# A change to a kernel

A Trainium2 kernel in raw Bass. Each change is traced through the code before it is run; then its result is given, and at the end why.

## The inputs

From the reference program:

~~~python
kernel_name = 'mk_adj_resnorm_d2_adj_r2_a0db2c'
~~~

The reference program's inputs, by name, type and shape:

~~~text
x: float32 [2048, 512]
adj: float32 [2048, 2048]
L1_gnn_W_seq: float32 [512, 512]
L1_gnn_a1: float32 [32]
L1_gnn_a2: float32 [32]
L1_gnn_W_out: float32 [512, 512]
L1_gnn_b_out: float32 [512]
~~~

## The kernel

This version passes the check below. Parts that the changes do not touch are left out, as marked.

~~~python
import concourse.bass as bass
from concourse import mybir
from contextlib import ExitStack
F32 = mybir.dt.float32
F32R = mybir.dt.float32r
I32 = mybir.dt.int32
U32 = mybir.dt.uint32
ALU = mybir.AluOpType
ACT = mybir.ActivationFunctionType
AX = mybir.AxisListType
RMAX = bass.bass_isa.ReduceOp.max
P = 128
N = 2048
D = 512
NB = N // P
CT = D // P
H = 16
DH = D // H
ROW = D + H
TOP = 8
SLOTS = TOP - 1
NARROW = 4
ALPHA = 0.2
MASK = -65500.0
FAR = 110.0
EPS = 1e-5
def pairs(eng, body, peeled=1):
    for b in range(2 * peeled):
        body(b, b % 2)
    with eng.Fori(peeled, NB // 2 - 1) as g:
        body(g * 2, 0)
        body(g * 2 + 1, 1)
    body(NB - 2, 0)
    body(NB - 1, 1)
def exists(b):
    return not isinstance(b, int) or 0 <= b < NB
class Chain:
    def __init__(self, eng, sem, done):
        self.eng, self.sem, self.done = eng, sem, done
    def __call__(self, step):
        step.then_inc(self.sem, 1)
        self.done = self.done + 1
        self.eng.wait_ge(self.sem, self.done)
def graph_kernel(nc, x, adj, w_seq, a1, a2, w_out, b_out, out):
    with ExitStack() as ctx:
        base = nc.sbuf_base + (-nc.sbuf_base) % 64
        K = 1024
        def at(name, offset, shape, dtype=F32):
            return nc.alloc_sbuf_tensor_at(name, shape, dtype, offset=base + offset)
        def psum(name, shape):
            return ctx.enter_context(nc.psum_tensor(name, shape, F32))
        def sem(name):
            return ctx.enter_context(nc.semaphore(name))
        v_hi = at("v_hi", 0, [P, NB, D], F32R)
        v_lo = at("v_lo", 32 * K, [P, NB, D], F32R)
        w_part = [at("w_hi", 0, [P, CT, D], F32R), at("w_lo", 8 * K, [P, CT, D], F32R)]
        wo_part = [at("wo_hi", 16 * K, [P, CT, D], F32R), at("wo_lo", 24 * K, [P, CT, D], F32R)]
        x1 = at("x1", 32 * K, [P, NB, D])
        w_raw = at("w_raw", 48 * K, [P, CT, D])
        wo_raw = at("wo_raw", 56 * K, [P, CT, D])
# ... lines 61 to 67 stand in the diff
        small = 144 * K
        a1b = at("a1b", small, [P, D])
        a2b = at("a2b", small + 2 * K, [P, D])
        bob = at("bob", small + 4 * K, [P, D])
        score_products = [at(f"score_products{i}", small + (6 + 2 * i) * K, [P, D]) for i in range(2)]
        table_tile = [at(f"table_tile{u}", small + 10 * K + u * 2112, [P, ROW]) for u in range(2)]
# ... lines 74 to 83 stand in the diff
        dense_s2 = at("dense_s2", 160 * K, [P, N])
        dense_score = at("dense_score", 168 * K, [P, N])
# ... lines 86 to 88 left out
        x_tile = [at(f"x_tile{u}", (192 + 2 * u) * K, [P, D]) for u in range(2)]
        x_norm = [at(f"x_norm{u}", (196 + 2 * u) * K, [P, D]) for u in range(2)]
        t_hi = at("t_hi", 200 * K, [P, CT, P], F32R)
        t_lo = at("t_lo", 202 * K, [P, CT, P], F32R)
        ident = at("ident", 204 * K, [P, P])
        s1 = at("s1", 204 * K + 512, [P, NB, H])
        tail = [205 * K + 512]
        def little(name, shape, dtype=F32):
            size = 4
            for s in shape[1:]:
                size *= s
            tail[0] += size + -size % 32
            return at(name, tail[0] - size - -size % 32, shape, dtype)
        ones = little("ones", [P, 1])
        row_sum = little("row_sum", [P, NB])
        deg = little("deg", [P, NB])
        deg_pos = little("deg_pos", [P, NB])
        neg_half = little("neg_half", [P, NB])
# ... lines 107 to 112 stand in the diff
        s2_range = little("s2_range", [P, 2 * H])
        s2_all = little("s2_all", [P, 2 * H])
        far = little("far", [P, 2])
        needs = little("needs", [P, 1 + NB])
        needs_all = little("needs_all", [P, 1 + NB])
        flags = little("flags", [P, 1 + NB], I32)
        block_val = little("block_val", [P, TOP])
        block_idx = little("block_idx", [P, TOP], U32)
        smax = little("smax", [P, H])
        ssum = little("ssum", [P, H])
        col = little("col", [P, 4])
        ps_t = psum("ps_t", [P, NB, P])
        ps_y = psum("ps_y", [P, 2, D])
# ... lines 126 to 138 left out
        x_in = [sem(f"x_in{i}") for i in range(4)]
# ... lines 140 to 147 left out
        dinv_ready = sem("dinv_ready")
        vhi_ready = sem("vhi_ready")
        v_ready = sem("v_ready")
        rows_in = [sem(f"rows_in{u}") for u in range(2)]
# ... lines 152 to 158 stand in the diff
        zt_step = sem("zt_step")
        zt_ready = sem("zt_ready")
        zhi_ready = sem("zhi_ready")
        z_ready = sem("z_ready")
        small_in = sem("small_in")
        w_in = sem("w_in")
        whi_ready = sem("whi_ready")
# ... lines 166 to 172 stand in the diff
        x1_ready = sem("x1_ready")
        x1_kept = sem("x1_kept")
# ... lines 175 to 181 left out
        tab_ready = sem("tab_ready")
        tab_out = [sem(f"tab_out{u}") for u in range(2)]
        top_step = sem("top_step")
        top_done = sem("top_done")
        top_kept = sem("top_kept")
        range_ready = sem("range_ready")
        range_all = sem("range_all")
        far_step = sem("far_step")
        needs_ready = sem("needs_ready")
        needs_reduced = sem("needs_reduced")
# ... lines 192 to 197 stand in the diff
                self.idx_ready = sem(name + "idx_ready")
                self.got = [sem(name + f"got{u}") for u in range(2)]
# ... lines 200 to 203 left out
                self.turned = sem(name + "turned")
                self.hi_ready = sem(name + "hi_ready")
# ... lines 206 to 214 stand in the diff
        near = Path("near_")
        full = Path("full_")
# ... lines 217 to 230 left out
        def _(sp):
            for q in range(4):
                sp.dma_start(stage[q][:], adj_b[q]).then_inc(first_in[q], 16)
            with sp.Fori(1, NB // 4) as g:
                for q in range(4):
                    sp.wait_ge(col_added, g * 4 + (q - 3))
                    sp.wait_ge(row_summed, g * 4 + (q - 3))
                    sp.dma_start(stage[q][:], adj_b[g * 4 + q]).then_inc(first_in[q], 16)
            def load_rows(n, b, u):
                sp.dma_start(stage[u][:], adj_b[b]).then_inc(rows_in[u], 16)
            def load_cols(b, u):
                sp.dma_start(stage[2 + u][:].rearrange("p (k i) -> p k i", i=P), adj_c[b]).then_inc(cols_in[u], 16)
            x_parts = x.rearrange("(b p) d -> p b d", p=P)
            for u in range(2):
# ... lines 245 to 255 stand in the diff
                if isinstance(b, int) and b + 2 >= NB:
                    load_rows(b + 2, b + 2 - NB, u)
                else:
                    load_rows(b + 2, b + 2, u)
                    sp.wait_ge(lo_ready, b + 1)
                    load_cols(b + 2, u)
            pairs(sp, first)
            sp.wait_ge(z_ready, NB)
            for u in range(2):
                sp.dma_start(x_tile[u][:], x_b[u]).then_inc(xt_in[u], 16)
            sp.dma_start(w_raw[:], w_v).then_inc(w_in, 16)
            sp.dma_start(wo_raw[:], wo_v).then_inc(w_in, 16)
            for vec, tile in ((a1, a1b), (a2, a2b)):
                sp.dma_start(tile[:].rearrange("p (h d) -> p h d", d=DH),
                             vec.rearrange("(a b d) -> a b d", a=1, b=1).to_broadcast([P, H, DH])).then_inc(small_in, 16)
            sp.dma_start(bob[:], row_of(b_out)).then_inc(small_in, 16)
            def store_table(b, u):
                sp.wait_ge(tab_ready, b + 1)
                sp.dma_start(table_b[b], table_tile[u][:]).then_inc(tab_out[u], 16)
            def second(b, u):
                if not isinstance(b, int) or b + 2 < NB:
                    sp.wait_ge(turned, b + (NB + 1))
                    apart(sp)
                    sp.wait_ge(top_done, b + 1)
                    load_rows(b + 2 + NB, b + 2, u)
                if not isinstance(b, int) or 1 <= b < NB - 1:
                    sp.wait_ge(x1_ready, b)
                    sp.dma_start(x_tile[1 - u][:], x_b[b + 1]).then_inc(xt_in[1 - u], 16)
# ... lines 284 to 290 left out
            def store_out(path):
                def store(b, u):
                    sp.wait_ge(path.out_ready, b + 1)
                    sp.dma_start(out_b[b], x_norm[u][:]).then_inc(path.out_done[u], 16)
                pairs(sp, store)
                for u in range(2):
                    sp.wait_ge(path.out_done[u], 16 * NB // 2)
# ... lines 298 to 301 left out
            with sp.Else():
                with nc.allow_non_contiguous_dma(reason="neighbour scores by head, once"):
                    sp.dma_start(s2_rows.rearrange("h (j o) -> h j o", o=1),
                                 table[:, D:ROW].rearrange("j (h o) -> h j o", o=1)).then_inc(s2_turned, 16)
                sp.wait_ge(s2_turned, 16)
                with sp.Fori(0, H) as h:
# ... lines 308 to 310 left out
                    with sp.Fori(0, NB) as b:
                        sp.wait_ge(dense_block, h * NB + b + 1)
                        sp.dma_start(stage[0][:], adj_b[b]).then_inc(block_in, 16)
                store_out(full)
            sp.nop()
        @block.gpsimd
# ... lines 317 to 322 stand in the diff
                                    pattern=[[-1, P]], channel_multiplier=1).then_inc(consts, 1)
            pool.wait_ge(deg_ready, 1)
            nc.gpsimd.tensor_tensor(deg_pow[:], deg_pos[:], neg_half[:], ALU.pow).then_inc(pow_ready, 1)
            def inv_std(ready, done, b, u):
                pool.wait_ge(ready, b + 1)
                nc.gpsimd.tensor_tensor(rstd[u][:], var_eps[u][:], neg_half[:, 0:1], ALU.pow).then_inc(done, 1)
            def second(b, u):
                if exists(b - 1):
                    inv_std(var_ready, rstd_ready, b - 1, 1 - u)
                    products(b - 1, 1 - u)
            def products(b, u):
                pool.wait_ge(seq_copied, b + 1)
                if exists(b - 1):
                    pool.wait_ge(tab_ready, b)
                else:
                    pool.wait_ge(small_in, 16 * 3)
# ... lines 339 to 353 stand in the diff
            with pool.If(dense == 0):
                def gather(b, u):
                    pool.wait_ge(near.idx_ready, b + 1)
# ... lines 357 to 360 left out
                    with pool.If(wide == 0):
                        fetch(NARROW - 1, u, 16 * (SLOTS - NARROW + 1))
                    with pool.Else():
                        for k in range(NARROW - 1, SLOTS):
                            fetch(k, u, 16)
                def fetch(k, u, add):
                    nc.gpsimd.indirect_dma_start(
                        out=rows_got[u][:, k, :], out_offset=None, in_=table,
                        in_offset=bass.IndirectOffsetOnAxis(ap=gather_idx[u][:, k:k + 1], axis=0),
                        bounds_check=N - 1, oob_is_err=False).then_inc(near.got[u], add)
                def step(b, u):
# ... lines 372 to 389 stand in the diff
            def sum_rows(b, q, loaded):
                act.wait_ge(first_in[q], loaded)
                if not isinstance(b, int) or b > 0:
                    act.wait_ge(row_summed, b)
                nc.scalar.activation(ps_t[:].rearrange("p k i -> p (k i)"), stage[q][:], ACT.Copy,
                                     accum_out=row_sum[:, bass.ds(b, 1)]).then_inc(row_summed, 1)
            for q in range(4):
                sum_rows(q, q, 16)
# ... lines 398 to 413 stand in the diff
                    act.wait_ge(prod2_done, b - 1)
                else:
                    act.wait_ge(prod1_done, NB - 1 + b)
                nc.scalar.copy(m_hi[u][:], ps_t[:]).then_inc(hi_ready, 1)
# ... lines 418 to 424 stand in the diff
                else:
                    lead_a(0, 0)
                if exists(b - 1):
                    lead_z(b - 1, 1 - u)
            pairs(act, first)
            lead_z(NB - 1, 1)
            def keep(b, u):
                act.wait_ge(x1_turned, b + 1)
                if exists(b - 1):
                    act.wait_ge(seq_done, b)
# ... lines 435 to 441 stand in the diff
                nc.scalar.copy(table_tile[u][:, 0:D], ps_q[:]).then_inc(seq_copied, 1)
            def second(b, u):
                if exists(b + 1):
                    lead_a(b + 1, 1 - u)
                if not exists(b - 1):
                    act.wait_ge(w_in, 32)
                    nc.scalar.copy(w_part[0][:], w_raw[:]).then_inc(whi_ready, 1)
# ... lines 449 to 464 stand in the diff
                def exp_slots(b):
                    act.wait_ge(near.shifted, b + 1)
                    nc.scalar.activation(scores[1][:], scores[0][:], ACT.Exp).then_inc(near.exp_ready, 1)
                def step(b, u):
                    exp_slots(b)
                    if exists(b - 1):
# ... lines 471 to 480 stand in the diff
                    nc.scalar.activation(dense_tmp[:], dense_score[:], ACT.Exp, bias=col[:, 1:2],
                                         accum_out=col[:, 2:3]).then_inc(dense_exp, 1)
                    act.wait_ge(dense_turned, t + 1)
                    nc.scalar.copy(dense_pT[:], ps_t[:]).then_inc(dense_copied, 1)
                def step(b, u):
# ... lines 486 to 496 stand in the diff
                dve.wait_ge(first_in[q], loaded)
                dve.wait_ge(col_added, b)
                nc.vector.tensor_tensor(col_partial[:], col_partial[:], stage[q][:], ALU.add).then_inc(col_added, 1)
            for q in range(1, 4):
                add_block(q, q, 16)
            with dve.Fori(1, NB // 4) as g:
# ... lines 503 to 505 left out
            dve.wait_ge(col_summed, 1)
            step = Chain(dve, deg_step, 0)
# ... lines 508 to 530 stand in the diff
            def take_z(b, u):
                step = Chain(dve, zt_step, b)
                step(nc.vector.tensor_tensor(x_tile[u][:], v_hi[:, b, :].bitcast(F32), v_lo[:, b, :].bitcast(F32), ALU.add))
                dve.wait_ge(prod1_done, b + 1)
                nc.vector.scalar_tensor_tensor(out=x_norm[u][:], in0=ps_y[:, u, :], scalar=0.5, in1=x_tile[u][:],
                                               op0=ALU.mult, op1=ALU.add).then_inc(zt_ready, 1)
# ... lines 537 to 544 stand in the diff
                    rest_s(b + 1, 1 - u)
                else:
                    rest_a(0, 0)
# ... lines 548 to 554 stand in the diff
                dve.wait_ge(rows_in[u], b * 8 + (16 - 8 * u + 16 * NB // 2))
                if exists(b - 1):
                    dve.wait_ge(top_kept, b)
                apart(dve)
                step(nc.vector.max(block_val[:], stage[u][:]))
                apart(dve)
# ... lines 561 to 566 stand in the diff
                step(nc.vector.bn_aggr(mean_var[u][:], stats[:]))
                nc.vector.tensor_scalar(var_eps[u][:], mean_var[u][:, 1:2], EPS, None, ALU.add).then_inc(ready, 1)
            def normed(b, u, back):
                dve.wait_ge(back, b + 1)
                return nc.vector.tensor_scalar(x_norm[u][:], x_tile[u][:], mean_var[u][:, 0:1], rstd[u][:], ALU.subtract, ALU.mult)
            def take_x1(b, u):
                step = Chain(dve, norm_step, b * 3)
                dve.wait_ge(xt_in[u], b * 8 + 16 - 8 * u)
                dve.wait_ge(prod2_done, b + 1)
                step(nc.vector.tensor_tensor(x_tile[u][:], ps_y[:, u, :], x_tile[u][:], ALU.add))
                if exists(b - 2):
                    dve.wait_ge(x1_kept, b - 1)
                deviations(x_tile[u][:], u, step, var_ready)
                normed(b, u, rstd_ready).then_inc(x1_ready, 1)
            def rest_t(b, u):
                dve.wait_ge(thi_ready, b + 1)
                nc.vector.tensor_tensor(t_lo[:], ps_x[:], t_hi[:].bitcast(F32), ALU.subtract).then_inc(t_ready, 1)
            def sum_scores(b, u):
                step = Chain(dve, tab_step, b * 3)
                dve.wait_ge(products_ready, b * 2 + 2)
                if exists(b - 1):
                    dve.wait_ge(tab_ready, b)
                step(nc.vector.tensor_reduce(s1[:, b, :], score_products[0][:].rearrange("p (h d) -> p h d", d=DH), AX.X, ALU.add))
                s2 = table_tile[u][:, D:ROW]
                if exists(b - 2):
                    dve.wait_ge(tab_out[u], b * 8 if u == 0 else b * 8 - 8)
                step(nc.vector.tensor_reduce(s2, score_products[1][:].rearrange("p (h d) -> p h d", d=DH), AX.X, ALU.add))
                step(nc.vector.tensor_tensor(s2_range[:, 0:H], s2_range[:, 0:H], s2, ALU.max))
                nc.vector.scalar_tensor_tensor(out=s2_range[:, H:2 * H], in0=s2, scalar=-1.0, in1=s2_range[:, H:2 * H],
                                               op0=ALU.mult, op1=ALU.max).then_inc(tab_ready, 1)
            def second(b, u):
                if exists(b - 1):
                    take_x1(b - 1, 1 - u)
# ... lines 600 to 626 stand in the diff
            step(nc.vector.tensor_scalar(far[:, 1:2], far[:, 0:1], FAR, -1.0, ALU.add, ALU.mult))
            step(nc.vector.tensor_scalar(far_mask[:], far_mask[:], far[:, 1:2], None, ALU.is_lt))
            step(nc.vector.scalar_tensor_tensor(out=top_val[:], in0=far_mask[:], scalar=-1e30, in1=top_val[:], op0=ALU.mult, op1=ALU.add))
            step(nc.vector.scalar_tensor_tensor(out=slot_idx[:], in0=far_mask[:], scalar=1e6, in1=idx_f[:], op0=ALU.mult, op1=ALU.add))
            step(nc.vector.tensor_scalar(needs[:, 1:1 + NB], far_mask[:, :, NARROW], -1.0, 1.0, ALU.mult, ALU.add))
            step(nc.vector.tensor_reduce(far[:, 0:1], far_mask[:, :, TOP - 1], AX.X, ALU.min))
            nc.vector.tensor_scalar(needs[:, 0:1], far[:, 0:1], -1.0, 1.0, ALU.mult, ALU.add).then_inc(needs_ready, 1)
            dve.wait_ge(needs_reduced, 1)
            nc.vector.tensor_copy(flags[:], needs_all[:]).then_inc(flags_ready, 1)
            def rest_hidden(path, b):
# ... lines 637 to 656 stand in the diff
            dense = dve.value_load(flags[0:1, 0:1], min_val=0, max_val=1)
            with dve.If(dense == 0):
                def indices(b, u):
                    nc.vector.tensor_copy(gather_idx[u][:], slot_idx[:, b, :]).then_inc(near.idx_ready, 1)
                def weigh_rows(b, u):
                    dve.wait_ge(near.got[u], (b + 2) * (8 * SLOTS) if u == 0 else (b + 1) * (8 * SLOTS))
# ... lines 663 to 665 left out
                    with dve.Else():
                        weigh_slots(b, u, SLOTS)
                def weigh_slots(b, u, n):
# ... lines 669 to 678 left out
                    nc.vector.tensor_tensor(t0, t2, over_slots(smax[:]), ALU.subtract).then_inc(near.shifted, 1)
                    dve.wait_ge(near.exp_ready, b + 1)
                    step(nc.vector.tensor_reduce(ssum[:], t1.rearrange("p k h -> p h k"), AX.X, ALU.add))
                    step(nc.vector.reciprocal(ssum[:], ssum[:]))
                    step(nc.vector.tensor_tensor(t2, t1, over_slots(ssum[:]), ALU.mult))
                    if exists(b - 2):
                        dve.wait_ge(near.turned, b - 1)
                    nc.vector.tensor_tensor(
                        rows_weighted[u][:, 0:n, :].rearrange("p k (h d) -> p (k h) d", d=DH),
                        got[:, :, 0:D].rearrange("p k (h d) -> p k h d", d=DH),
                        t2.rearrange("p k (h o) -> p k h o", o=1).to_broadcast([P, n, H, DH]), ALU.mult).then_inc(near.weighted, 1)
                indices(0, 0)
                indices(1, 1)
                def body(b, u):
                    weigh_rows(b, u)
# ... lines 694 to 712 stand in the diff
                    dve.wait_ge(head_in, h * 32 + 32)
                    apart(dve)
                    with dve.Fori(0, NB) as b:
                        t = h * NB + b
                        step = Chain(dve, dense_step, t * 6)
                        step(nc.vector.tensor_scalar(dense_score[:], dense_s2[:], s1[:, b, bass.ds(h, 1)], None, ALU.add))
                        step(nc.vector.scalar_tensor_tensor(out=dense_tmp[:], in0=dense_score[:], scalar=ALPHA, in1=dense_score[:],
                                                            op0=ALU.mult, op1=ALU.max))
                        dve.wait_ge(block_in, t * 16 + 16)
                        step(nc.vector.tensor_scalar(stage[0][:], stage[0][:], -1.0, 1.0, ALU.mult, ALU.add))
                        step(nc.vector.scalar_tensor_tensor(out=dense_score[:], in0=stage[0][:], scalar=MASK, in1=dense_tmp[:],
                                                            op0=ALU.mult, op1=ALU.add))
                        step(nc.vector.tensor_reduce(col[:, 0:1], dense_score[:], AX.X, ALU.max))
                        nc.vector.tensor_scalar(col[:, 1:2], col[:, 0:1], -1.0, None, ALU.mult).then_inc(dense_shifted, 1)
# ... lines 727 to 729 left out
                        nc.vector.tensor_scalar(hidden[:, b, bass.ds(h * DH, DH)], ps_q[:, 0:DH], col[:, 3:4], None,
                                                ALU.mult).then_inc(dense_block, 1)
                dve.wait_ge(dense_block, H * NB + 1)
                def body(b, u):
                    if exists(b - 2):
                        dve.wait_ge(full.turned, b - 1)
                    nc.vector.tensor_copy(rows_weighted[u][:, 0, :], hidden[:, b, :]).then_inc(full.weighted, 1)
# ... lines 737 to 746 stand in the diff
            pe.wait_ge(consts, 3)
            pe.wait_ge(col_added, NB)
            for k in range(NB):
                mm = nc.tensor.matmul(ps_q[:, k:k + 1], col_partial[:, k * P:(k + 1) * P], ones[:],
                                      start=(k == 0), stop=(k == NB - 1), skip_group_check=True)
            mm.then_inc(col_summed, 1)
            def turn_adj(n, u):
                pe.wait_ge(rows_in[u], n * 8 + 16 - 8 * u)
                if not isinstance(n, int) or n >= 1:
                    if isinstance(n, int) and n > NB:
                        pe.wait_ge(lo_ready, n)
                    elif isinstance(n, int):
                        pe.wait_ge(s_summed, n)
                    else:
                        pe.wait_ge(ps_free[0], n)
                for k in range(NB):
                    mm = nc.tensor.transpose(ps_t[:, k, :], stage[u][:, k * P:(k + 1) * P], ident[:])
                mm.then_inc(turned, 1)
            ps_free = [None]
            def product(b, u, ks, hi, lo, last, done):
                for k in ks:
# ... lines 768 to 771 left out
                    for n, (m, v) in enumerate(((m_hi, hi), (m_hi, lo), (m_lo, hi))):
                        mm = nc.tensor.matmul(ps_y[:, u, :], m[u][:, k, :], v[:, k, :],
                                              start=(k == 0 and n == 0), stop=(k == NB - 1 and n == 2))
                if last:
                    mm.then_inc(done, 1)
# ... lines 777 to 779 left out
            def first(b, u):
                turn_adj(b + 1, 1 - u)
                pe.wait_ge(lo_ready, b + 1)
                if exists(b - 2):
                    pe.wait_ge(zt_ready, b - 1)
                product(b, u, range(NB), v_hi, v_lo, True, prod1_done)
            pairs(pe, first)
            ps_free[0] = lo_ready
            def turn_x1(b, u):
                pe.wait_ge(x1_ready, b + 1)
                if exists(b - 1):
                    pe.wait_ge(t_ready, b)
# ... lines 792 to 801 stand in the diff
                if exists(b - 1):
# ... lines 803 to 805 left out
                project(ps_q[:], w_part, seq_done)
            def second(b, u):
                if exists(b + 1):
                    turn_adj(b + (NB + 1), 1 - u)
                pe.wait_ge(lo_ready, b + (NB + 1))
# ... lines 811 to 821 left out
            pairs(pe, second)
            turn_x1(NB - 1, 1)
            features(NB - 1)
            def turn_hidden(path, b, u, slots):
                if exists(b - 1):
                    pe.wait_ge(path.lo_ready, b)
                for c in range(CT):
                    for k in range(slots):
                        mm = nc.tensor.matmul(ps_x[:, c, :], rows_weighted[u][:, k, c * P:(c + 1) * P], ident[:],
                                              start=(k == 0), stop=(k == slots - 1))
                mm.then_inc(path.turned, 1)
# ... lines 833 to 841 stand in the diff
                    pe.wait_ge(near.weighted, b + 1)
                    wide = pe.value_load(flags[0:1, bass.ds(b + 1, 1)], min_val=0, max_val=1)
                    with pe.If(wide == 0):
                        turn_hidden(near, b, u, NARROW)
                    with pe.Else():
# ... lines 847 to 853 stand in the diff
                    pe.wait_ge(dense_exp, t + 1)
                    for k in range(NB):
                        mm = nc.tensor.transpose(ps_t[:, k, :], dense_tmp[:, k * P:(k + 1) * P], ident[:])
                    mm.then_inc(dense_turned, 1)
                    pe.wait_ge(dense_copied, t + 1)
                    for k in range(NB):
                        mm = nc.tensor.matmul(ps_q[:, 0:DH], dense_pT[:, k, :], dense_seq[:, k, :], start=(k == 0), stop=(k == NB - 1))
                    mm.then_inc(dense_prod, 1)
                def step(b, u):
# ... lines 863 to 869 stand in the diff
def kernel(**inputs):
# ... lines 871 to 887 left out
~~~

## The check

Each version is built for the chip and then run in the instruction-level simulator with its race detector on. The run must end, and the outputs must be finite and agree with the reference within bounds. A version can fail by a data race, a semaphore race, a deadlock, NaN or inf, wrong values, a read of memory that it has not written, or a refusal by the build. The simulator fills memory that was never written with NaN and refuses most reads of bytes that still belong to an earlier tile. The race detector takes semaphore waits and drains, with what follows from them, as order. Queue order serves between TensorE's matmuls and transposes, except in the row-tile case below; on another engine it does not order a compute instruction's write after an earlier compute instruction's read, whatever the distance. It also counts as data races, when nothing orders them, two engines on one PSUM bank and 32-partition quadrant, reads included; two matmuls from different row tiles of one tiling mode into one bank and quadrant; and two Pool instructions in which different Q7 cores both read or both write the same 16 partitions, the cores being counted from each operand's start partition. A wait on an engine's compute instruction covers its earlier compute instructions. Most reads of SBUF or PSUM bytes last written under another tensor's name are refused, padding included.

## Change 1, to the kernel above

~~~diff
--- before.py
+++ after.py
@@ -61,7 +61,7 @@
         xs = at("xs", 64 * K, [P, NB, D])
         z_hi = at("z_hi", 64 * K, [P, NB, D], F32R)
         z_lo = at("z_lo", 96 * K, [P, NB, D], F32R)
-        rows_got = [at(f"rows_got{u}", 64 * K + u * 15 * K, [P, SLOTS, ROW]) for u in range(2)]
+        rows_got = [at(f"rows_got{u}", (160, 128)[u] * K, [P, SLOTS, ROW]) for u in range(2)]
         rows_weighted = [at(f"rows_weighted{u}", 96 * K + u * 15 * K, [P, SLOTS, D]) for u in range(2)]
         hidden = at("hidden", 64 * K, [P, NB, D])
         stage = [at(f"stage{q}", (128 + 8 * q) * K, [P, N]) for q in range(4)]
@@ -74,10 +74,13 @@
         top_val = at("top_val", small + 10 * K + 4224, [P, NB, TOP])
         top_idx = at("top_idx", small + 10 * K + 4736, [P, NB, TOP], U32)
         gather_idx = [at(f"gather_idx{u}", small + 10 * K + 5248 + 32 * u, [P, TOP], U32) for u in range(2)]
-        scores = [at(f"scores{i}", small + 6 * K + i * 512, [P, SLOTS, H]) for i in range(3)]
-        far_mask = at("far_mask", small + 8 * K, [P, NB, TOP])
-        idx_f = at("idx_f", small + 8 * K + 512, [P, NB, TOP])
-        slot_idx = at("slot_idx", small + 9 * K, [P, NB, TOP], U32)
+        ones_row = at("ones_row", small + 10 * K + 5376, [P, P], F32R)
+        b_part = [at("b_hi", small + 6 * K, [P, D], F32R), at("b_lo", small + 8 * K, [P, D], F32R)]
+        behind = 4 * SLOTS * ROW
+        scores = [at(f"scores{i}", 160 * K + behind + i * 512, [P, SLOTS, H]) for i in range(3)]
+        far_mask = at("far_mask", 128 * K + behind, [P, NB, TOP])
+        idx_f = at("idx_f", 128 * K + behind + 512, [P, NB, TOP])
+        slot_idx = at("slot_idx", 128 * K + behind + 1024, [P, NB, TOP], U32)
         m_hi = [at(f"m_hi{u}", (160 + 16 * u) * K, [P, NB, P], F32R) for u in range(2)]
         m_lo = [at(f"m_lo{u}", (168 + 16 * u) * K, [P, NB, P], F32R) for u in range(2)]
         col_partial = at("col_partial", 168 * K, [P, N])
@@ -107,6 +110,9 @@
         deg_pow = little("deg_pow", [P, NB])
         dinv = little("dinv", [P, NB])
         stats = little("stats", [P, 6])
+        minus_one = little("minus_one", [P, 1])
+        neg_mean = little("neg_mean", [P, 1])
+        shift = [little(f"shift{u}", [P, 1]) for u in range(2)]
         mean_var = [little(f"mean_var{u}", [P, 2]) for u in range(2)]
         var_eps = [little(f"var_eps{u}", [P, 1]) for u in range(2)]
         rstd = [little(f"rstd{u}", [P, 1]) for u in range(2)]
@@ -152,7 +158,6 @@
         cols_in = [sem(f"cols_in{u}") for u in range(2)]
         turned = sem("turned")
         s_summed = sem("s_summed")
-        t_read = sem("t_read")
         hi_ready = sem("hi_ready")
         lo_ready = sem("lo_ready")
         prod1_done = sem("prod1_done")
@@ -166,7 +171,6 @@
         w_ready = sem("w_ready")
         xt_in = [sem(f"xt_in{u}") for u in range(2)]
         prod2_done = sem("prod2_done")
-        y_read = sem("y_read")
         norm_step = sem("norm_step")
         var_ready = sem("var_ready")
         rstd_ready = sem("rstd_ready")
@@ -192,6 +196,8 @@
         flags_ready = sem("flags_ready")
         table_done = sem("table_done")
         got_clear = sem("got_clear")
+        bias_hi_ready = sem("bias_hi_ready")
+        bias_ready = sem("bias_ready")
         passed = sem("passed")
         class Path:
             def __init__(self, name):
@@ -206,9 +212,10 @@
                 self.lo_ready = sem(name + "lo_ready")
                 self.projected = sem(name + "projected")
                 self.tail_step = sem(name + "tail_step")
-                self.min_ready = sem(name + "min_ready")
+                self.relu_ready = sem(name + "relu_ready")
                 self.elu_exp = sem(name + "elu_exp")
                 self.var_ready = sem(name + "var_ready")
+                self.rstd_step = sem(name + "rstd_step")
                 self.rstd_ready = sem(name + "rstd_ready")
                 self.out_ready = sem(name + "out_ready")
                 self.out_done = [sem(name + f"out_done{u}") for u in range(2)]
@@ -245,11 +252,12 @@
                 sp.wait_ge(col_added, NB - 3 + u)
                 sp.wait_ge(row_summed, NB - 3 + u)
                 load_rows(u, u, u)
-                for i in range(2 * u, 2 * u + 2):
-                    sp.dma_start(xs[:, 4 * i:4 * i + 4, :], x_parts[:, 4 * i:4 * i + 4, :]).then_inc(x_in[i], 16)
+                sp.dma_start(xs[:, 8 * u:8 * u + 4, :], x_parts[:, 8 * u:8 * u + 4, :]).then_inc(x_in[2 * u], 16)
+            for u in range(2):
                 sp.wait_ge(col_added, NB - 1 + u)
                 sp.wait_ge(row_summed, NB - 1 + u)
                 load_cols(u, u)
+                sp.dma_start(xs[:, 8 * u + 4:8 * u + 8, :], x_parts[:, 8 * u + 4:8 * u + 8, :]).then_inc(x_in[2 * u + 1], 16)
             def first(b, u):
                 sp.wait_ge(turned, b + 1)
                 apart(sp)
@@ -317,6 +325,7 @@
         def _(pool):
             nc.gpsimd.memset(ident[:], 0.0).then_inc(consts, 1)
             nc.gpsimd.memset(neg_half[:], -0.5)
+            nc.gpsimd.memset(minus_one[:], -1.0)
             nc.gpsimd.memset(ones[:], 1.0).then_inc(consts, 1)
             pool.wait_ge(consts, 2)
             nc.gpsimd.affine_select(out=ident[:], in_=ident[:], compare_op=ALU.not_equal, fill=1.0, base=0,
@@ -339,15 +348,23 @@
                 nc.gpsimd.tensor_tensor(score_products[0][:], table_tile[u][:, 0:D], a1b[:], ALU.mult).then_inc(products_ready, 1)
                 nc.gpsimd.tensor_tensor(score_products[1][:], table_tile[u][:, 0:D], a2b[:], ALU.mult).then_inc(products_ready, 1)
             pairs(pool, second)
-            pool.wait_ge(prod2_done, NB)
+            pool.wait_ge(prod2_done, NB - 1)
+            nc.gpsimd.memset(rows_got[0][:], 0.0).then_inc(got_clear, 1)
+            pool.wait_ge(turned, 2 * NB)
+            pool.wait_ge(top_done, NB)
+            nc.gpsimd.memset(rows_got[1][:], 0.0).then_inc(got_clear, 1)
             inv_std(var_ready, rstd_ready, NB - 1, 1)
-            nc.gpsimd.memset(rows_got[0][:], 0.0).then_inc(got_clear, 1)
             products(NB - 1, 1)
             pool.wait_ge(range_ready, 1)
             nc.gpsimd.partition_all_reduce(s2_all[:], s2_range[:], P, RMAX).then_inc(range_all, 1)
-            nc.gpsimd.memset(rows_got[1][:], 0.0).then_inc(got_clear, 1)
             pool.wait_ge(needs_ready, 1)
             nc.gpsimd.partition_all_reduce(needs_all[:], needs[:], P, RMAX).then_inc(needs_reduced, 1)
+            def inv_std_shift(path, b, u):
+                inv_std(path.var_ready, path.rstd_step, b, u)
+                nc.gpsimd.tensor_tensor(neg_mean[:], mean_var[u][:, 0:1], minus_one[:], ALU.mult).then_inc(path.rstd_step, 1)
+                pool.wait_ge(path.rstd_step, b * 2 + 2)
+                nc.gpsimd.tensor_tensor(shift[u][:], neg_mean[:], rstd[u][:], ALU.mult).then_inc(path.rstd_ready, 1)
+                pool.wait_ge(path.rstd_ready, b + 1)
             pool.wait_ge(flags_ready, 1)
             pool.wait_ge(table_done, 1)
             dense = pool.value_load(flags[0:1, 0:1], min_val=0, max_val=1)
@@ -372,18 +389,18 @@
                     if exists(b + 1):
                         gather(b + 1, 1 - u)
                     if exists(b - 2):
-                        inv_std(near.var_ready, near.rstd_ready, b - 2, u)
+                        inv_std_shift(near, b - 2, u)
                 pool.wait_ge(got_clear, 2)
                 gather(0, 0)
                 pairs(pool, step)
-                inv_std(near.var_ready, near.rstd_ready, NB - 2, 0)
-                inv_std(near.var_ready, near.rstd_ready, NB - 1, 1)
+                inv_std_shift(near, NB - 2, 0)
+                inv_std_shift(near, NB - 1, 1)
             with pool.Else():
                 def step(b, u):
                     if exists(b - 1):
-                        inv_std(full.var_ready, full.rstd_ready, b - 1, 1 - u)
+                        inv_std_shift(full, b - 1, 1 - u)
                 pairs(pool, step)
-                inv_std(full.var_ready, full.rstd_ready, NB - 1, 1)
+                inv_std_shift(full, NB - 1, 1)
             pool.nop()
         @block.scalar
         def _(act):
@@ -398,16 +415,18 @@
             with act.Fori(1, NB // 4) as g:
                 for q in range(4):
                     sum_rows(g * 4 + q, q, g * 16 + 16)
-            act.wait_ge(dinv_ready, 1)
-            for k in range(NB):
-                if k % 4 == 0:
-                    act.wait_ge(x_in[k // 4], 16)
-                nc.scalar.activation(v_hi[:, k, :], xs[:, k, :], ACT.Copy, scale=dinv[:, k:k + 1]).then_inc(vhi_ready, 1)
             def lead_s(b, u):
                 act.wait_ge(s_summed, b + 1)
                 if exists(b - 2):
                     act.wait_ge(prod1_done, b - 1)
                 nc.scalar.copy(m_hi[u][:], stage[2 + u][:].rearrange("p (k i) -> p k i", i=P)).then_inc(hi_ready, 1)
+            act.wait_ge(dinv_ready, 1)
+            for k in range(NB):
+                if k == 3:
+                    lead_s(0, 0)
+                if k % 4 == 0:
+                    act.wait_ge(x_in[k // 4], 16)
+                nc.scalar.activation(v_hi[:, k, :], xs[:, k, :], ACT.Copy, scale=dinv[:, k:k + 1]).then_inc(vhi_ready, 1)
             def lead_a(b, u):
                 act.wait_ge(turned, b + (NB + 1))
                 if exists(b - 2):
@@ -418,7 +437,6 @@
             def lead_z(b, u):
                 act.wait_ge(zt_ready, b + 1)
                 nc.scalar.activation(z_hi[:, b, :], x_norm[u][:], ACT.Copy, scale=dinv[:, bass.ds(b, 1)]).then_inc(zhi_ready, 1)
-            lead_s(0, 0)
             def first(b, u):
                 if exists(b + 1):
                     lead_s(b + 1, 1 - u)
@@ -435,7 +453,7 @@
                 nc.scalar.copy(t_hi[:], ps_x[:]).then_inc(thi_ready, 1)
                 if not exists(b - 1):
                     act.wait_ge(w_ready, 2)
-                nc.scalar.copy(x1[:, b, :], x_norm[u][:]).then_inc(x1_kept, 1)
+                nc.scalar.activation(x1[:, b, :], x_norm[u][:], ACT.Copy, bias=-1.0).then_inc(x1_kept, 1)
                 act.wait_ge(seq_done, b + 1)
                 if exists(b - 2):
                     act.wait_ge(tab_out[u], b * 8 if u == 0 else b * 8 - 8)
@@ -449,16 +467,26 @@
                     nc.scalar.copy(wo_part[0][:], wo_raw[:]).then_inc(whi_ready, 1)
                 if exists(b - 1):
                     keep(b - 1, 1 - u)
-            pairs(act, second)
+            pairs(act, second, peeled=2)
             keep(NB - 1, 1)
+            act.wait_ge(small_in, 16 * 3)
+            act.wait_ge(tab_ready, NB)
+            nc.scalar.copy(b_part[0][:], bob[:]).then_inc(bias_hi_ready, 1)
+            nc.scalar.activation(ones_row[:], ident[:], ACT.Copy, scale=0.0, bias=1.0).then_inc(bias_ready, 1)
             def lead_hidden(path, b):
                 act.wait_ge(path.turned, b + 1)
                 if exists(b - 1):
                     act.wait_ge(path.projected, b)
                 nc.scalar.copy(t_hi[:], ps_x[:]).then_inc(path.hi_ready, 1)
             def elu_exp(path, b, u):
-                act.wait_ge(path.min_ready, b + 1)
-                nc.scalar.activation(x_norm[u][:], x_norm[u][:], ACT.Exp).then_inc(path.elu_exp, 1)
+                if exists(b - 2):
+                    act.wait_ge(path.out_done[u], b * 8 if u == 0 else b * 8 - 8)
+                act.wait_ge(path.projected, b + 1)
+                nc.scalar.activation(x_norm[u][:], ps_y[:, u, :], ACT.Exp).then_inc(path.elu_exp, 1)
+            def normed_out(path, b, u):
+                act.wait_ge(path.rstd_ready, b + 1)
+                nc.scalar.activation(x_norm[u][:], x_tile[u][:], ACT.Identity, bias=shift[u][:],
+                                     scale=rstd[u][:]).then_inc(path.out_ready, 1)
             act.wait_ge(flags_ready, 1)
             dense = act.value_load(flags[0:1, 0:1], min_val=0, max_val=1)
             with act.If(dense == 0):
@@ -471,10 +499,15 @@
                         lead_hidden(near, b - 1)
                     if exists(b - 2):
                         elu_exp(near, b - 2, u)
-                pairs(act, step)
+                    if exists(b - 3):
+                        normed_out(near, b - 3, 1 - u)
+                pairs(act, step, peeled=2)
                 lead_hidden(near, NB - 1)
                 elu_exp(near, NB - 2, 0)
+                normed_out(near, NB - 3, 1)
                 elu_exp(near, NB - 1, 1)
+                normed_out(near, NB - 2, 0)
+                normed_out(near, NB - 1, 1)
             with act.Else():
                 with act.Fori(0, H * NB) as t:
                     act.wait_ge(dense_shifted, t + 1)
@@ -486,11 +519,24 @@
                     lead_hidden(full, b)
                     if exists(b - 1):
                         elu_exp(full, b - 1, 1 - u)
-                pairs(act, step)
+                    if exists(b - 2):
+                        normed_out(full, b - 2, u)
+                pairs(act, step, peeled=2)
                 elu_exp(full, NB - 1, 1)
+                normed_out(full, NB - 2, 0)
+                normed_out(full, NB - 1, 1)
             act.nop()
         @block.vector
         def _(dve):
+            def cols(u):
+                return stage[2 + u][:].rearrange("p (k i) -> p k i", i=P)
+            def sum_s(b, u):
+                dve.wait_ge(turned, b + 1)
+                dve.wait_ge(cols_in[u], b * 8 + 16 - 8 * u)
+                nc.vector.tensor_tensor(cols(u), ps_t[:], cols(u), ALU.add).then_inc(s_summed, 1)
+            def rest_s(b, u):
+                dve.wait_ge(hi_ready, b + 1)
+                nc.vector.tensor_tensor(m_lo[u][:], cols(u), m_hi[u][:].bitcast(F32), ALU.subtract).then_inc(lo_ready, 1)
             dve.wait_ge(first_in[0], 16)
             nc.vector.tensor_copy(col_partial[:], stage[0][:]).then_inc(col_added, 1)
             def add_block(b, q, loaded):
@@ -508,23 +554,20 @@
             step(nc.vector.tensor_tensor(deg[:], ps_q[:, 0:NB], row_sum[:], ALU.add))
             step(nc.vector.tensor_scalar(deg[:], deg[:], 0.5, 1.0, ALU.mult, ALU.add))
             nc.vector.tensor_scalar(deg_pos[:], deg[:], 1.2e-38, None, ALU.max).then_inc(deg_ready, 1)
+            sum_s(0, 0)
             dve.wait_ge(pow_ready, 1)
             nc.vector.scalar_tensor_tensor(out=dinv[:], in0=deg[:], scalar=0.0, in1=deg_pow[:],
                                            op0=ALU.is_gt, op1=ALU.mult).then_inc(dinv_ready, 1)
             dve.wait_ge(dinv_ready, 1)
-            with dve.Fori(0, NB) as k:
+            def rest_v(k):
                 dve.wait_ge(vhi_ready, k + 1)
                 nc.vector.scalar_tensor_tensor(out=v_lo[:, k, :], in0=xs[:, k, :], scalar=dinv[:, bass.ds(k, 1)],
                                                in1=v_hi[:, k, :].bitcast(F32), op0=ALU.mult, op1=ALU.subtract).then_inc(v_ready, 1)
-            def cols(u):
-                return stage[2 + u][:].rearrange("p (k i) -> p k i", i=P)
-            def sum_s(b, u):
-                dve.wait_ge(turned, b + 1)
-                dve.wait_ge(cols_in[u], b * 8 + 16 - 8 * u)
-                nc.vector.tensor_tensor(cols(u), ps_t[:], cols(u), ALU.add).then_inc(s_summed, 1)
-            def rest_s(b, u):
-                dve.wait_ge(hi_ready, b + 1)
-                nc.vector.tensor_tensor(m_lo[u][:], cols(u), m_hi[u][:].bitcast(F32), ALU.subtract).then_inc(lo_ready, 1)
+            for k in range(3):
+                rest_v(k)
+            rest_s(0, 0)
+            with dve.Fori(3, NB) as k:
+                rest_v(k)
             def rest_a(b, u):
                 dve.wait_ge(hi_ready, b + (NB + 1))
                 nc.vector.tensor_tensor(m_lo[u][:], ps_t[:], m_hi[u][:].bitcast(F32), ALU.subtract).then_inc(lo_ready, 1)
@@ -537,8 +580,6 @@
                 dve.wait_ge(zhi_ready, b + 1)
                 nc.vector.scalar_tensor_tensor(out=z_lo[:, b, :], in0=x_norm[u][:], scalar=dinv[:, bass.ds(b, 1)],
                                                in1=z_hi[:, b, :].bitcast(F32), op0=ALU.mult, op1=ALU.subtract).then_inc(z_ready, 1)
-            sum_s(0, 0)
-            rest_s(0, 0)
             def first(b, u):
                 if exists(b + 1):
                     sum_s(b + 1, 1 - u)
@@ -548,7 +589,6 @@
                 if exists(b - 1):
                     take_z(b - 1, 1 - u)
             pairs(dve, first)
-            take_z(NB - 1, 1)
             nc.vector.memset(s2_range[:], -3e38)
             def search(b, u):
                 step = Chain(dve, top_step, b * 2)
@@ -561,6 +601,8 @@
                 step(nc.vector.max_index(block_idx[:], block_val[:], stage[u][:]))
                 nc.vector.tensor_copy(top_val[:, b, :], block_val[:]).then_inc(top_done, 1)
                 nc.vector.tensor_copy(top_idx[:, b, :], block_idx[:]).then_inc(top_kept, 1)
+            search(0, 0)
+            take_z(NB - 1, 1)
             def deviations(src, u, step, ready):
                 step(nc.vector.bn_stats(stats[:], src))
                 apart(dve)
@@ -600,27 +642,33 @@
                 if exists(b + 1):
                     rest_a(b + 1, 1 - u)
                 if not exists(b - 1):
+                    search(1, 1)
                     dve.wait_ge(whi_ready, 2)
                     nc.vector.tensor_tensor(w_part[1][:], w_raw[:], w_part[0][:].bitcast(F32), ALU.subtract).then_inc(w_ready, 1)
                     nc.vector.tensor_tensor(wo_part[1][:], wo_raw[:], wo_part[0][:].bitcast(F32), ALU.subtract).then_inc(w_ready, 1)
-                    search(0, 0)
                 if exists(b - 1):
                     rest_t(b - 1, 1 - u)
-                if exists(b + 1):
+                if exists(b - 1) and exists(b + 1):
                     search(b + 1, 1 - u)
                 if exists(b - 1):
                     sum_scores(b - 1, 1 - u)
-            pairs(dve, second)
+            pairs(dve, second, peeled=2)
+            dve.wait_ge(turned, 2 * NB)
+            dve.wait_ge(prod2_done, NB - 1)
+            dve.wait_ge(top_kept, NB)
+            step = Chain(dve, far_step, 0)
+            step(nc.vector.tensor_scalar(top_val[:], top_val[:], -1.0, 1.0, ALU.mult, ALU.add))
+            step(nc.vector.tensor_scalar(top_val[:], top_val[:], MASK, None, ALU.mult))
+            step(nc.vector.tensor_tensor(far_mask[:], top_val[:], top_val[:, :, 0:1].to_broadcast([P, NB, TOP]), ALU.subtract))
+            step(nc.vector.tensor_copy(idx_f[:], top_idx[:]))
+            step(nc.vector.memset(scores[0][:], 0.0))
             take_x1(NB - 1, 1)
             rest_t(NB - 1, 1)
             sum_scores(NB - 1, 1)
             nc.vector.memset(far[:], 0.0).then_inc(range_ready, 1)
-            step = Chain(dve, far_step, 0)
-            step(nc.vector.memset(scores[0][:], 0.0))
-            step(nc.vector.tensor_scalar(top_val[:], top_val[:], -1.0, 1.0, ALU.mult, ALU.add))
-            step(nc.vector.tensor_scalar(top_val[:], top_val[:], MASK, None, ALU.mult))
-            step(nc.vector.tensor_tensor(far_mask[:], top_val[:], top_val[:, :, 0:1].to_broadcast([P, NB, TOP]), ALU.subtract))
-            step(nc.vector.tensor_copy(idx_f[:], top_idx[:]))
+            dve.wait_ge(bias_hi_ready, 1)
+            nc.vector.tensor_tensor(b_part[1][:], bob[:], b_part[0][:].bitcast(F32), ALU.subtract).then_inc(bias_ready, 1)
+            step = Chain(dve, far_step, 5)
             dve.wait_ge(range_all, 1)
             step(nc.vector.tensor_tensor(ssum[:], s2_all[:, 0:H], s2_all[:, H:2 * H], ALU.add))
             step(nc.vector.tensor_reduce(far[:, 0:1], ssum[:], AX.X, ALU.max))
@@ -637,20 +685,16 @@
                 dve.wait_ge(path.hi_ready, b + 1)
                 nc.vector.tensor_tensor(t_lo[:], ps_x[:], t_hi[:].bitcast(F32), ALU.subtract).then_inc(path.lo_ready, 1)
             def finish(path, b, u):
-                step = Chain(dve, path.tail_step, b * 5)
-                dve.wait_ge(path.projected, b + 1)
+                step = Chain(dve, path.tail_step, b * 3)
                 if exists(b - 2):
-                    dve.wait_ge(path.out_done[u], b * 8 if u == 0 else b * 8 - 8)
-                step(nc.vector.tensor_tensor(x_tile[u][:], ps_y[:, u, :], bob[:], ALU.add))
-                nc.vector.tensor_scalar(x_norm[u][:], x_tile[u][:], 0.0, None, ALU.min).then_inc(path.min_ready, 1)
+                    dve.wait_ge(path.out_ready, b - 1)
                 dve.wait_ge(path.elu_exp, b + 1)
-                step(nc.vector.scalar_tensor_tensor(out=x_tile[u][:], in0=x_tile[u][:], scalar=0.0, in1=x_norm[u][:],
-                                                    op0=ALU.max, op1=ALU.add))
-                step(nc.vector.scalar_tensor_tensor(out=x_tile[u][:], in0=x_tile[u][:], scalar=-1.0, in1=x1[:, b, :],
-                                                    op0=ALU.add, op1=ALU.add))
+                nc.vector.scalar_tensor_tensor(out=x_tile[u][:], in0=ps_y[:, u, :], scalar=0.0, in1=x1[:, b, :],
+                                               op0=ALU.max, op1=ALU.add).then_inc(path.relu_ready, 1)
+                dve.wait_ge(path.relu_ready, b + 1)
+                step(nc.vector.scalar_tensor_tensor(out=x_tile[u][:], in0=x_norm[u][:], scalar=1.0, in1=x_tile[u][:],
+                                                    op0=ALU.min, op1=ALU.add))
                 deviations(x_tile[u][:], u, step, path.var_ready)
-            def emit(path, b, u):
-                normed(b, u, path.rstd_ready).then_inc(path.out_ready, 1)
             dve.wait_ge(flags_ready, 1)
             dve.wait_ge(x1_kept, NB)
             dve.wait_ge(small_in, 16 * 3)
@@ -694,19 +738,14 @@
                     if exists(b + 2):
                         dve.wait_ge(near.weighted, b + 1)
                         indices(b + 2, u)
-                    if exists(b - 3):
-                        emit(near, b - 3, 1 - u)
                     if exists(b - 1):
                         rest_hidden(near, b - 1)
                     if exists(b - 2):
                         finish(near, b - 2, u)
                 pairs(dve, body, peeled=2)
-                emit(near, NB - 3, 1)
                 rest_hidden(near, NB - 1)
                 finish(near, NB - 2, 0)
-                emit(near, NB - 2, 0)
                 finish(near, NB - 1, 1)
-                emit(near, NB - 1, 1)
             with dve.Else():
                 dve.sem_inc(dense_block, 1)
                 with dve.Fori(0, H) as h:
@@ -737,10 +776,8 @@
                     rest_hidden(full, b)
                     if exists(b - 1):
                         finish(full, b - 1, 1 - u)
-                        emit(full, b - 1, 1 - u)
-                pairs(dve, body)
+                pairs(dve, body, peeled=2)
                 finish(full, NB - 1, 1)
-                emit(full, NB - 1, 1)
             dve.nop()
         @block.tensor
         def _(pe):
@@ -792,10 +829,13 @@
                 for c in range(CT):
                     mm = nc.tensor.transpose(ps_x[:, c, :], x_norm[u][:, c * P:(c + 1) * P], ident[:])
                 mm.then_inc(x1_turned, 1)
-            def project(dst, w, done):
+            def project(dst, w, done, bias=()):
+                for n, part in enumerate(bias):
+                    nc.tensor.matmul(dst, ones_row[0:1, :], part[0:1, :], start=(n == 0), stop=False)
                 for c in range(CT):
                     for n, (t, v) in enumerate(((t_hi, w[0]), (t_hi, w[1]), (t_lo, w[0]))):
-                        mm = nc.tensor.matmul(dst, t[:, c, :], v[:, c, :], start=(c == 0 and n == 0), stop=(c == CT - 1 and n == 2))
+                        mm = nc.tensor.matmul(dst, t[:, c, :], v[:, c, :], start=(c == 0 and n == 0 and not bias),
+                                              stop=(c == CT - 1 and n == 2))
                 mm.then_inc(done, 1)
             def features(b):
                 pe.wait_ge(t_ready, b + 1)
@@ -833,9 +873,10 @@
             def project_out(path, b, u):
                 pe.wait_ge(path.lo_ready, b + 1)
                 if exists(b - 2):
-                    pe.wait_ge(path.min_ready, b - 1)
-                project(ps_y[:, u, :], wo_part, path.projected)
+                    pe.wait_ge(path.relu_ready, b - 1)
+                project(ps_y[:, u, :], wo_part, path.projected, b_part)
             pe.wait_ge(flags_ready, 1)
+            pe.wait_ge(bias_ready, 2)
             dense = pe.value_load(flags[0:1, 0:1], min_val=0, max_val=1)
             with pe.If(dense == 0):
                 def step(b, u):
@@ -847,7 +888,7 @@
                         turn_hidden(near, b, u, SLOTS)
                     if exists(b - 1):
                         project_out(near, b - 1, 1 - u)
-                pairs(pe, step)
+                pairs(pe, step, peeled=2)
                 project_out(near, NB - 1, 1)
             with pe.Else():
                 with pe.Fori(0, H * NB) as t:
@@ -863,7 +904,7 @@
                     pe.wait_ge(full.weighted, b + 1)
                     turn_hidden(full, b, u, 1)
                     project_out(full, b, u)
-                pairs(pe, step)
+                pairs(pe, step, peeled=2)
             pe.nop()
 _INS = ['x', 'adj', 'L1_gnn_W_seq', 'L1_gnn_a1', 'L1_gnn_a2', 'L1_gnn_W_out', 'L1_gnn_b_out']
 _OUTS = [((2048, 512), 'float32')]
~~~

### Trace

1. Hunks in order.
- `rows_got` moves to 160K and 128K. `scores`, `far_mask`, `idx_f` and `slot_idx` move behind them. `ones_row` and `b_part` are new, as are `minus_one`, `neg_mean` and `shift`.
- Semaphores: `t_read` and `y_read` go; `bias_hi_ready`, `bias_ready` and `rstd_step` come; `min_ready` becomes `relu_ready`.
- SP: row loads go first, then columns; the `xs` parts are split between the two loops.
- Pool: the clears move and `inv_std_shift` is added.
- ACT: `lead_s(0, 0)` moves inside the `v_hi` loop, `x1` is kept minus one, `b_part[0]` and `ones_row` are written, the exponential comes straight from `ps_y`, and `normed_out` is added.
- DVE: `sum_s(0,0)`, `rest_s(0,0)`, `search(0,0)`, `search(1,1)` and the far preparation move; `finish` is rewritten; `emit` goes.
- PE: the bias matmuls, and waits on `relu_ready` and `bias_ready`.

2. Space. `behind` = 4·7·528 = 14784, a multiple of 32. The third score ends at 14784+1024+448 = 16256, and `slot_idx` ends at 14784+1536 = 16320. Both stay under 16384. `ones_row` ends at small+10240+5376+512 = small+16128, below 160K, and starts past `gather_idx`, which ends at 5312. The new little tensors add 4·32 bytes from a start of 205K+512; the full tail is not needed for growth this small.

3. Can the clear of `rows_got[0]` meet `m_hi[0]` or `m_lo[0]`? Their last user is product b=14. `pool.wait_ge(prod2_done, NB - 1)` asks for 15, so products 0 to 14 are done. Product 15 reads `m[1]` at 176K to 192K. ACT's copy and DVE's subtraction for b=14 come before PE's product through `lo_ready`. Ordered.

4. Can the clear of `rows_got[1]` meet `stage[0]` or `stage[1]`? `turned` 32 covers turn_adj(31), and `top_done` 16 covers the max and max_index of search(15). The loads of n=30 and n=31 were waited on by those readers. Pool blocks here before `inv_std(…15)`, but search(15) stands in DVE's second(14), ahead of take_x1(15), so no cycle forms.

5. DVE's early far preparation writes `far_mask` and `idx_f` in `stage[1]`'s bytes, and `scores[0]` in `m_lo[0]`'s bytes. The three waits are `turned` 32, `prod2_done` 15 and `top_kept` 16. The last covers DVE's own reads in search(15) and makes both top arrays complete. Five steps run from 0 to 5, and the later Chain starts at 5. The counts agree.

6. search(0,0) now runs before take_z(15,1). Its stage load is n=16, the ninth on `rows_in[0]`: 0+16+128 = 144 = 9·16. SP issues it in first(14) after `turned` 15, with no need of z. `top_val` lies inside `stage[3]`. Was column block 15 still being read there? rest_s(15) ran in first(14), and ACT's read came before it through `hi_ready`. take_z(14)'s chained step and search's own two waited steps follow rest_s(15) before `top_val` is written. search(1) uses chain values 2 to 4 in second(0), and second(1) takes search(2). Block 15 comes in second(14), so each block is searched once.

7. Start of the first product. SP: `stage[0]` needs count 13, `stage[1]` 14, `stage[2]` 15 and `stage[3]` 16, as written. `x_in[2u]` covers blocks 8u to 8u+3, and `x_in[2u+1]` covers the next four, which matches k//4. ACT does v_hi 0, 1, 2, then lead_s(0), then v_hi 3. DVE does sum_s(0), dinv, rest_v 0 to 2, rest_s(0), then rest_v 3. lead_s needs only `s_summed` 1, so there is no cycle. `m_lo[0]` covers `col_partial`, whose PE reads ended at `col_summed`.

8. `lo_ready` 1 can now come before most of `v_lo` is written; formerly it followed all of it. PE therefore needs its own wait on `v_ready`. The lines at 768 to 771, inside `product`, are left out, and `v_ready` has no printed wait. DVE still increments it once per k. No fault can be shown from this, but it stays the main uncertainty.

9. Bias operands. ACT writes `b_part[0]` over `score_products[0]` after `tab_ready` 16, which follows DVE's chained reads. DVE writes `b_part[1]` after `bias_hi_ready`, its own read of `score_products[1]` having been waited on in the chain. `ones_row` reads `ident`, complete since PE's `consts` wait, and 0·ident+1 = 1. `bias_ready` totals 2 and PE waits for 2, so neither increment alone can satisfy it. The matmul is [1,128] by [1,512], both F32R, into one 2 KiB bank. Only n==0 starts the group; the later matmuls carry start False. K=1 and K=128 at row 0 are not two row tiles of one mode.

10. Is a float bias with Copy legal? The Trainium skill's ScalarE page allows immediate scale and bias on an ACTIVATE, and Identity takes two [P,1] pointer operands.

11. Values: max(y,0)+(x1−1)+min(exp(y),1) equals ELU(y)+x1. The result is normalised as x·rstd + (−mean·rstd). Only `finish` reads the shifted `x1`. The DVE operation has one PSUM input and one SBUF input.

12. PSUM `ps_y[u]`: `projected` releases ACT's read, `elu_exp` releases DVE's read, and `relu_ready` b−1 releases PE's write for b. For b=2 that is 1, which is finish(0). ACT and DVE never share the bank at once.

13. Reuse of the tail tiles. `x_norm[u]`: exp(b) waits on `out_done`; b=2 gives 16, b=3 gives 16, and b=15 gives 112, the seven stores of 1 to 13. `x_tile[u]`, `mean_var`, `rstd` and `shift`: finish(b) waits for `out_ready` b−1, which covers normed_out(b−2), itself after Pool. `neg_mean` is single, and Pool waits for `rstd_ready` b+1 before the next use. `minus_one` stands before the `ones` memset that the `consts` wait covers. The tail chain has 3 steps per block, matching b*3.

14. Near pipeline at b=8. ACT does exp_slots(8), lead_hidden(7), elu_exp(6), normed_out(5). DVE does weigh(8), indices(10), rest_hidden(7), finish(6). finish(6) needs `out_ready` 5, given by ACT step 7. normed_out(5) needs Pool step 7, fed by finish(5) in DVE body 7. PE step 7 gives projection 6. At the end ACT runs normed_out(13) before elu_exp(15), whose 112 needs it. No cycle. With two pairs peeled, the first symbolic b is 4, so b−3 and the inner b−4 exist. The full path lags by one less and closes the same way.

15. Dense path: `dense_s2` and `dense_score` lie over `rows_got[0]` and `scores`. Pool's clears come before its reduction and so before `flags_ready`, which DVE waits on. The placements in lines 86 to 88 are left out.

16. Weighing. No printed line shows a fault. The riskiest new access is the pair of clears over `m_hi[0]` and the stage buffers, closed by `pool.wait_ge(prod2_done, NB - 1)` and `pool.wait_ge(top_done, NB)`. The doubt left is the unseen `v_ready` wait, which would give a race or an unwritten read. The forecast is a pass.

Verdict before the run: it passes the check (chance of passing: 80 in 100).

### Result

The version passed the check.

## Why change 1 passed

A near version failed with a data race:

~~~text
PsumBankConflict: PSUM bank conflict (core 0): DVE READ(ps_y) and the earlier Activation READ(ps_y) both use PSUM bank 4, partitions 0-31, and nothing orders them: the earlier instruction is Activation instruction #138 and engine DVE is only synchronized with Activation instructions through #137.
Prior Instruction I-1221 : ACT Activation wait:S[near_projected]>=1 out=[dt.float32@x_norm0_102_set:[[512, 128], [1, 512]]] in=[dt.float32@ps_y_set:[[1024, 128], [1, 512]], 0, 1, 0] func=ActivationFunctionType.Exp  update:S[near_elu_exp]++1
[cut]
~~~

From that version to this one:

~~~diff
--- before.py
+++ after.py
@@ -689,9 +689,8 @@
                 if exists(b - 2):
                     dve.wait_ge(path.out_ready, b - 1)
-                dve.wait_ge(path.projected, b + 1)
+                dve.wait_ge(path.elu_exp, b + 1)
                 nc.vector.scalar_tensor_tensor(out=x_tile[u][:], in0=ps_y[:, u, :], scalar=0.0, in1=x1[:, b, :],
                                                op0=ALU.max, op1=ALU.add).then_inc(path.relu_ready, 1)
                 dve.wait_ge(path.relu_ready, b + 1)
-                dve.wait_ge(path.elu_exp, b + 1)
                 step(nc.vector.scalar_tensor_tensor(out=x_tile[u][:], in0=x_norm[u][:], scalar=1.0, in1=x_tile[u][:],
                                                     op0=ALU.min, op1=ALU.add))
@@ -876,5 +875,4 @@
                 if exists(b - 2):
                     pe.wait_ge(path.relu_ready, b - 1)
-                    pe.wait_ge(path.elu_exp, b - 1)
                 project(ps_y[:, u, :], wo_part, path.projected, b_part)
             pe.wait_ge(flags_ready, 1)
~~~

The easiest break is the output tail. `elu_exp` now reads `ps_y[:, u, :]` on ACT, and `finish` reads the same bank on DVE for `max(y, 0)`. In the kernel before the change, only DVE read `ps_y` there; ACT worked on `x_norm`.

The check counts two engines on one PSUM bank and quadrant as a race, reads included. The PSUM page says the same of hardware: a ScalarE read beside a VectorE read raises `PSUM_COLLISION`.

The near version let both readers start from `path.projected`. The message shows this for `near_projected>=1`: the Exp activation (I-1221, Activation instruction #138) and a DVE read meet in bank 4, while DVE is synchronized only through #137. DVE waited on `elu_exp` only after its own read.

Here `dve.wait_ge(path.elu_exp, b + 1)` stands before the DVE read. The order is project, Exp, DVE read, each by a semaphore.

The same line makes PE's removed `elu_exp` wait unnecessary. `relu_ready` comes from a DVE instruction that runs after that wait. For b=2, `pe.wait_ge(path.relu_ready, b - 1)` asks for 1, which covers ACT's and DVE's reads of block 0. Keeping only the PE removal without the moved wait was not run.

The trace in hindsight. The forecast was right. 

Step 12 decided it: "ACT and DVE never share the bank at once" rests on `elu_exp` releasing the DVE read. It did not say that `relu_ready` therefore covers ACT's read too, which PE's write for b needs. Step 16 named the Pool clears as the riskiest access and left this one out.

Step 8 rested on left-out lines in `product`. The pass settles, for the simulator, that the first product's reads of `v_lo` are ordered after their writes; which line does it is not printed. Step 15 likewise left the dense placements in lines 86 to 88 open. The pass does not show whether the dense branch was taken.

To carry over. When a second engine starts reading a PSUM tile straight after a matmul, check that one reader waits for the other as well as for the matmul, and that the semaphore PE waits on before reuse follows both reads.
